# A change to a kernel

A Trainium2 kernel in Tile for eight cores. Each change is traced through the code before it is run; then its result is given, and at the end why.

## The inputs

From the reference program:

~~~python
kernel_name = 'mk_sandwich_d1_jaxref_r2_dba93c'
_drawn_inputs = setup_float32
def setup_float32(seed: int=0):
    np.random.seed(seed)
    _w = jnp.asarray
    def _L0_attn_setup():
        import math
        import jax, jax.numpy as jnp
        import numpy as np
        B, S, D, H = (2, 1024, 512, 16)
        HD = D // H
        key = jax.random.key(0)
        k1, k2, k3 = jax.random.split(key, 3)
        h = jax.random.normal(k1, (B, S, D), dtype=jnp.float32)
        Wqvk = jax.random.normal(k2, (D, 3 * D), dtype=jnp.float32) * (1.0 / math.sqrt(D))
        Wo = jax.random.normal(k3, (D, D), dtype=jnp.float32) * (1.0 / math.sqrt(D))
        return {'h': h, 'Wqvk': Wqvk, 'Wo': Wo}
    _L0_attn_in = _L0_attn_setup()
    def _L0_ffn_setup():
        import jax, jax.numpy as jnp
        import numpy as np
        B, S, D_MODEL, D_FF = (4, 1024, 512, 2048)
        def _quantum_transform(hidden, theta, w_real, w_imag):
            imag = w_imag * jnp.sin(theta + hidden * 0.1)
            quantum_phase = jnp.cos(theta) * w_real + jnp.sin(theta) * w_imag
            return hidden + quantum_phase * imag * 0.1
        key = jax.random.key(0)
        ks = jax.random.split(key, 8)
        return {'x': jax.random.normal(ks[0], (B, S, D_MODEL), dtype=jnp.float32), 'W1': jax.random.normal(ks[1], (D_MODEL, D_FF), dtype=jnp.float32) * (1.0 / np.sqrt(D_MODEL)), 'b1': jnp.zeros((D_FF,), dtype=jnp.float32), 'quantum_phases': jax.random.normal(ks[2], (D_FF,), dtype=jnp.float32) * (2.0 * np.pi), 'quantum_weights_real': jax.random.normal(ks[3], (D_FF,), dtype=jnp.float32) * 0.1, 'quantum_weights_imag': jax.random.normal(ks[4], (D_FF,), dtype=jnp.float32) * 0.1, 'W2': jax.random.normal(ks[5], (D_FF, D_MODEL), dtype=jnp.float32) * (1.0 / np.sqrt(D_FF)), 'b2': jnp.zeros((D_MODEL,), dtype=jnp.float32)}
    _L0_ffn_in = _L0_ffn_setup()
    _d = {'L0_attn_h': _L0_attn_in['h'], 'L0_attn_Wqvk': _L0_attn_in['Wqvk'], 'L0_attn_Wo': _L0_attn_in['Wo'], 'L0_ffn_W1': _L0_ffn_in['W1'], 'L0_ffn_b1': _L0_ffn_in['b1'], 'L0_ffn_quantum_phases': _L0_ffn_in['quantum_phases'], 'L0_ffn_quantum_weights_real': _L0_ffn_in['quantum_weights_real'], 'L0_ffn_quantum_weights_imag': _L0_ffn_in['quantum_weights_imag'], 'L0_ffn_W2': _L0_ffn_in['W2'], 'L0_ffn_b2': _L0_ffn_in['b2']}
    _x0 = _d['L0_attn_h']
    _d['L0_attn_h'] = jax.random.normal(jax.random.fold_in(jax.random.key(0), 1), (8, 1024, 512), dtype=_x0.dtype)
    del _x0
    return _d
def setup_float32(seed=0):
    import zlib
    import numpy as np
    out = dict(_drawn_inputs(seed))
    spreads = {'L0_ffn_b1': (0.0, 0.1), 'L0_ffn_b2': (0.0, 0.1)}
    factors = {'L0_ffn_quantum_phases': 8.0,
     'L0_ffn_quantum_weights_real': 39.4,
     'L0_ffn_quantum_weights_imag': 8.0}
    for name, (base, spread) in spreads.items():
        noise = np.random.default_rng([zlib.crc32(name.encode()), seed]).standard_normal(out[name].shape)
        drawn = base * np.exp(spread * noise) if base else spread * noise
        out[name] = jnp.asarray(drawn.astype(out[name].dtype))
    for name, factor in factors.items():
        out[name] = (out[name] * factor).astype(out[name].dtype)
    return out
def setup_inputs():
    return {k: jnp.asarray(v).astype(jnp.bfloat16) for k, v in setup_float32(0).items()}
~~~

## The kernel

This version passes the check below.

~~~python
import math
import concourse.bass as bass
import concourse.tile as tile
from concourse import mybir
from concourse.kernels.custom_comms.operand import get_peer_info
from concourse.libnrt import PhysicalAddress, logical_to_physical_core_id
BF = mybir.dt.bfloat16
F32 = mybir.dt.float32
F16 = mybir.dt.float16
ACT = mybir.ActivationFunctionType
ALU = mybir.AluOpType
S, D, H, HD, FF = 1024, 512, 16, 32, 2048
NT = S // 128
NK = D // 128
NF = FF // 128
EPS = 1e-5
SCALE = 1.0 / math.sqrt(D)
TWO_PI = 6.283185
I32, I16 = mybir.dt.int32, mybir.dt.int16
TURN = 65536.0
LIMIT = 60.0
def input_shard_spec():
    return {"L0_attn_h": (("core_a", "core_b", "hbm"), None, None)}
def kernel(tc, ins, outs):
    nc = tc.nc
    out = outs[0]
    x_d = ins["L0_attn_h"]
    with (
        tc.sbuf_pool(name="const", bufs=1) as cp,
        tc.sbuf_pool(name="act", bufs=1) as ap,
        tc.sbuf_pool(name="work", bufs=2) as wp,
        tc.sbuf_pool(name="small", bufs=6) as sp,
        tc.psum_pool(name="ps", bufs=1) as pp,
    ):
        E = mybir.EngineType
        x = ap.tile([128, NT, D], BF, name="x")
        xv = x_d[0].rearrange("(t p) d -> p t d", p=128)
        wq, wv, wk = (cp.tile([128, NK, D], BF, name=n) for n in ("wq", "wv", "wk"))
        wqv = ins["L0_attn_Wqvk"].rearrange("(k p) n -> p k n", p=128)
        wo = cp.tile([128, NK, D], BF, name="wo")
        w1 = cp.tile([128, NK, FF], BF, name="w1")
        w2 = cp.tile([128, NF, D], BF, name="w2")
        vecs = cp.tile([64, 128], BF, name="vecs")
        b2 = cp.tile([128, D], BF, name="b2")
        for t in range(4):
            (nc.sync, nc.scalar)[t % 2].dma_start(out=x[:, t, :], in_=xv[:, t, :])
        nc.sync.dma_start(out=wv[:], in_=wqv[:, :, D : 2 * D])
        nc.scalar.dma_start(out=wk[:], in_=wqv[:, :, 2 * D :])
        nc.sync.dma_start(out=wq[:], in_=wqv[:, :, 0:D])
        nc.sync.dma_start(out=x[:, 4:8, :], in_=xv[:, 4:8, :])
        for i, n in enumerate(
            ("L0_ffn_quantum_phases", "L0_ffn_quantum_weights_real", "L0_ffn_quantum_weights_imag", "L0_ffn_b1")
        ):
            nc.sync.dma_start(out=vecs[16 * i : 16 * i + 16, :], in_=ins[n].rearrange("(t p) -> t p", p=128))
        nc.sync.dma_start(out=wo[:], in_=ins["L0_attn_Wo"].rearrange("(k p) n -> p k n", p=128))
        nc.sync.dma_start(out=w1[:], in_=ins["L0_ffn_W1"].rearrange("(k p) n -> p k n", p=128))
        nc.sync.dma_start(out=w2[:], in_=ins["L0_ffn_W2"].rearrange("(k p) n -> p k n", p=128))
        nc.sync.dma_start(out=b2[:], in_=ins["L0_ffn_b2"][:].partition_broadcast(128))
        ident = cp.tile([128, 128], BF, name="ident")
        nc.vector.memset(ident[:], 1.0)
        nc.gpsimd.affine_select(
            out=ident[:], in_=ident[:], pattern=[[-1, 128]], compare_op=ALU.is_equal, fill=0.0, base=0, channel_multiplier=1
        )
        epst = cp.tile([128, 1], F32, name="epst")
        nc.vector.memset(epst[:], EPS)
        mhalf = cp.tile([128, 1], F32, name="mhalf")
        nc.vector.memset(mhalf[:], -0.5)
        v = ap.tile([128, NT, H, HD + 1], BF, name="v")
        nc.gpsimd.memset(v[:, :, :, HD : HD + 1], 1.0)
        rest = ap.tile([128, 4, D], BF, name="rest")
        nc.gpsimd.memset(rest[:], 0.0)
        o = ap.tile([128, NT, D], BF, name="o")
        warm = o[:, 0, :]
        nc.vector.memset(warm, 1.0)
        def mm_tile(dt=F32):
            t = pp.tile([128, 512], dt, name="mm", tag="mm", bufs=2)
            return t
        def low_half(i32):
            return i32.bitcast(I16).rearrange("p (n two) -> p n two", two=2)[:, :, 0]
        vt = cp.tile([128, 64], F32, name="vt")
        turns = cp.tile([128, 2, 16], F32, name="turns")
        amp = cp.tile([128, 16], F32, name="amp")
        ph, wr, wi, b1 = (vt[:, 16 * i : 16 * i + 16] for i in range(4))
        def consts():
            vt_ps = mm_tile(BF)
            nc.tensor.transpose(vt_ps[:, :64], vecs[:], ident[:64, :64])
            nc.vector.tensor_copy(vt[:], vt_ps[:, :64])
            for c in range(2):
                nc.vector.tensor_scalar(turns[:, c, :], ph, TURN / (2 * math.pi), c * TURN / 4, ALU.mult, ALU.add)
        def amplitudes():
            sc_i = cp.tile([128, 2, 16], I32, name="sc_i")
            nc.vector.tensor_copy(sc_i[:], turns[:])
            sc = cp.tile([128, 2, 16], F32, name="sc")
            sin = nc.scalar.activation(
                sc[:],
                low_half(sc_i[:].rearrange("p a b -> p (a b)")).rearrange("p (a b) -> p a b", a=2),
                ACT.Sin,
                scale=TWO_PI / TURN,
            )
            chain("sin", sin)
            tmp = cp.tile([128, 16], F32, name="tmp")
            nc.vector.tensor_mul(amp[:], sc[:, 1, :], wr)
            nc.vector.tensor_mul(tmp[:], sc[:, 0, :], wi)
            nc.vector.tensor_add(amp[:], amp[:], tmp[:])
            nc.vector.tensor_mul(amp[:], amp[:], wi)
            nc.vector.tensor_scalar(amp[:], amp[:], 0.1, None, ALU.mult)
        fill = []
        def add(cost, fn, label=None):
            fill.append((cost, fn, label))
        def capture(fn):
            at = len(fill)
            fn()
            items = fill[at:]
            del fill[at:]
            return items
        credit = [0.0]
        def run(budget):
            credit[0] += budget
            while fill and credit[0] > 0.5 * fill[0][0]:
                cost, fn, _ = fill.pop(0)
                fn()
                credit[0] -= cost
            if not fill:
                credit[0] = 0.0
        def need(label):
            while any(l == label for _, _, l in fill):
                fill.pop(0)[1]()
        def moments(src):
            st = sp.tile([128, 6], F32, name="st")
            nc.vector.bn_stats(st[:], src)
            mv = sp.tile([128, 2], F32, name="mv")
            nc.vector.bn_aggr(mv[:], st[:])
            return mv
        def stats(src):
            mv = moments(src)
            rs = sp.tile([128, 1], F32, name="rs")
            ve = sp.tile([128, 1], F32, name="ve")
            nc.gpsimd.tensor_scalar(ve[:], mv[:, 1:2], EPS, None, ALU.add)
            nc.gpsimd.tensor_tensor(rs[:], ve[:], mhalf[:], ALU.pow)
            return mv, rs
        def stats_sqrt(src):
            mv = moments(src)
            rs = sp.tile([128, 1], F32, name="rs")
            chain("sqrt", nc.scalar.activation(rs[:], mv[:, 1:2], ACT.Sqrt, bias=epst[:]))
            nc.vector.reciprocal(rs[:], rs[:])
            return mv, rs
        def normed(src, mv, rs, name, on_act=False):
            xn = wp.tile([128, D], BF, name=name, tag=name, bufs=2 if name == "yn" else 4)
            if on_act:
                nm = sp.tile([128, 1], F32, name="nm")
                nc.gpsimd.tensor_scalar(nm[:], mv[:, 0:1], rs[:], -1.0, ALU.mult, ALU.mult)
                nc.scalar.activation(xn[:], src, ACT.Identity, bias=nm[:], scale=rs[:])
            else:
                nc.vector.tensor_scalar(xn[:], src, mv[:, 0:1], rs[:], ALU.subtract, ALU.mult)
            return xn
        def transp(src, dst, on_act=False):
            ps = mm_tile(BF)
            for k in range(NK):
                nc.tensor.transpose(ps[:, k * 128 : k * 128 + 128], src[:, k * 128 : k * 128 + 128], ident[:])
            (nc.scalar.copy if on_act else nc.vector.tensor_copy)(dst, ps[:].rearrange("p (k n) -> p k n", k=NK))
        def matmuls(pairs, evac, label=None):
            def group():
                ps = mm_tile()
                for n, (lhsT, rhs) in enumerate(pairs):
                    nc.tensor.matmul(
                        ps[:], lhsT() if callable(lhsT) else lhsT, rhs, start=n == 0, stop=n == len(pairs) - 1
                    )
                evac(ps)
            add(265 * len(pairs), group, label)
        xnT = [ap.tile([128, NK, 512], BF, name=f"xnT{g}", tag=f"xnT{g}", bufs=1) for g in range(2)]
        qT = ap.tile([128, 4, S], BF, name="qT", tag="wide0", bufs=1)
        kT = ap.tile([128, 4, S], BF, name="kT", tag="wide1", bufs=1)
        def ln1(g):
            out = []
            for t in range(4):
                src = x[:, g * 4 + t, :]
                xn = normed(src, *(stats if g else stats_sqrt)(src), "xa")
                out.append(lambda xn=xn, t=t: transp(xn, xnT[g][:, :, t * 128 : t * 128 + 128], g == 0))
            return out
        top = cp.tile([128, 2, 4, 2], F32, name="top")
        def proj_qk(g, hg):
            c = hg * 128
            def evac(ps, n, dst):
                row = dst[:, hg, g * 512 : g * 512 + 512]
                (nc.scalar.copy if g == 0 and hg == 0 else nc.vector.tensor_copy)(row, ps[:])
                nc.vector.tensor_reduce(
                    out=top[:, n, hg, g : g + 1], in_=row, axis=mybir.AxisListType.X, op=ALU.max, apply_absolute_value=True
                )
            for n, (w, dst) in enumerate(((wk, kT), (wq, qT))):
                matmuls(
                    [(w[:, k, c : c + 128], xnT[g][:, k, :]) for k in range(NK)],
                    lambda ps, n=n, dst=dst: evac(ps, n, dst),
                    f"qk{g}{hg}",
                )
        def proj_v(g, t):
            matmuls(
                [(xnT[g][:, k, t * 128 : t * 128 + 128], wv[:, k, :]) for k in range(NK)],
                lambda ps: nc.scalar.copy(v[:, g * 4 + t, :, 0:HD], ps[:].rearrange("p (h e) -> p h e", h=H)),
                f"v{g}",
            )
        prev = {}
        def chain(kind, inst):
            if prev.get("kind", kind) != kind:
                prev["wall"] = prev["last"]
            if "wall" in prev:
                tc.add_manual_dep(
                    inst.ins,
                    prev["wall"].ins.name,
                    mybir.DependencyInfo(mybir.DependencyClass.NoSync, mybir.DependencyReason.DATA),
                    reason="few table switches",
                )
            prev["kind"], prev["last"] = kind, inst
        def scores(unit):
            n = len(unit)
            pt = wp.tile([128, 4, 512], BF, name="pt", tag="pt", bufs=6)
            pss = [pp.tile([128, 2, 512], F32, name="scp", tag="scp", bufs=3) for _ in range(2)]
            for c, (i, hg, tb) in enumerate(unit):
                for j in range(4):
                    nc.tensor.matmul(
                        pss[j // 2][:, j % 2, c * 128 : c * 128 + 128],
                        kT[32 * j : 32 * j + 32, hg, tb * 128 : tb * 128 + 128],
                        qT[32 * j : 32 * j + 32, hg, i * 128 : i * 128 + 128],
                        start=True,
                        stop=True,
                    )
            for half in range(2):
                ex = nc.scalar.activation(
                    pt[:, 2 * half : 2 * half + 2, : n * 128], pss[half][:, :, : n * 128], ACT.Exp, scale=SCALE
                )
                chain("exp", ex)
            for c, (i, hg, tb) in enumerate(unit):
                if i == tb:
                    dg = pt[:, :, c * 128 : c * 128 + 128]
                    nc.gpsimd.affine_select(
                        out=dg, in_=dg, pattern=[[0, 4], [1, 128]], compare_op=ALU.is_ge, fill=0.0, base=0, channel_multiplier=-1
                    )
            return pt
        def attn_out(part, where):
            po = mm_tile()
            m = len(part)
            for n, (i, hg) in enumerate(part):
                for j in range(4):
                    for tb in range(i + 1):
                        pt, c = where[i, hg, tb]
                        nc.tensor.matmul(
                            po[:, n * 132 + j * 33 : n * 132 + j * 33 + 33],
                            pt[:, j, c * 128 : c * 128 + 128],
                            v[:, tb, hg * 4 + j, :],
                            start=tb == 0,
                            stop=tb == i,
                        )
            pv = po[:, : m * 132].rearrange("p (n h e) -> p n h e", n=m, h=4)
            rc = sp.tile([128, m, 4], F32, name="rc", tag=f"rc{m}")
            nc.vector.reciprocal(rc[:], pv[:, :, :, HD])
            i, hg = part[0]
            if m == 1 or part[1][1] == hg:
                dst = o[:, i : i + m, hg * 128 : hg * 128 + 128].rearrange("p n (h e) -> p n h e", h=4)
            else:
                dst = o[:, i, hg * 128 : (hg + m) * 128].rearrange("p (n h e) -> p n h e", n=m, h=4)
            nc.vector.tensor_mul(dst, pv[:, :, :, 0:HD], rc[:].unsqueeze(3).broadcast_to([128, m, 4, HD]))
        def attention(triples, before, budget, after):
            where = {}
            late = []
            pts = []
            count = {}
            for u in range(0, len(triples) + 8, 4):
                unit = triples[u : u + 4]
                if unit:
                    for tr in unit:
                        before(*tr)
                    pts.append(scores(unit))
                    for c, tr in enumerate(unit):
                        where[tr] = (pts[-1], c)
                    late.append([(i, hg) for i, hg, tb in unit if i == tb])
                if u >= 8:
                    done = late.pop(0)
                    while done:
                        m = 1
                        if len(done) > 1 and (done[1][0] == done[0][0]) != (done[1][1] == done[0][1]):
                            m = 2
                        part, done = done[:m], done[m:]
                        need(f"v{part[-1][0] // 4}")
                        attn_out(part, where)
                        for i, _ in part:
                            count[i] = count.get(i, 0) + 1
                            if count[i] == 4:
                                after(i, pts[u // 4 - 1 :])
                run(budget(unit))
        def range_check():
            best = cp.tile([128, 2, 4], F32, name="best")
            nc.vector.tensor_tensor(best[:], top[:, :, :, 0], top[:, :, :, 1], ALU.max)
            prod = cp.tile([128, 4], F32, name="prod")
            nc.vector.tensor_mul(prod[:], best[:, 0, :], best[:, 1, :])
            nc.vector.tensor_scalar(prod[:], prod[:], 1e30, None, ALU.min)
            pm = cp.tile([128, 4, 4], BF, name="pm")
            for j in range(4):
                nc.vector.tensor_scalar(pm[:, j, :], prod[:], heads[:, j : j + 1], None, ALU.mult)
            box.append(pm)
        box = []
        def range_flag():
            pm = box[0]
            ps = mm_tile()
            nc.tensor.matmul(ps[0:1, :16], v[:, 0, 0, HD : HD + 1], pm[:].rearrange("p a b -> p (a b)"), start=True, stop=True)
            big = cp.tile([1, 1], F32, name="big")
            nc.vector.reduce_max(out=big[:], in_=ps[0:1, :16], axis=mybir.AxisListType.X)
            flag = cp.tile([1, 1], I32, name="flag")
            nc.vector.tensor_scalar(flag[:], big[:], LIMIT / SCALE, None, ALU.is_gt)
            regs.append(nc.values_load(flag[:], min_val=0, max_val=1))
        regs = []
        future = cp.tile([128, 15 * 128], BF, name="future")
        heads = cp.tile([128, 4], F32, name="heads")
        def masks():
            nc.gpsimd.memset(heads[:], 1.0)
            nc.gpsimd.affine_select(
                out=heads[:], in_=heads[:], pattern=[[-32, 4]], compare_op=ALU.is_ge, fill=0.0, base=0, channel_multiplier=1
            )
            nc.gpsimd.affine_select(
                out=heads[:], in_=heads[:], pattern=[[32, 4]], compare_op=ALU.is_ge, fill=0.0, base=31, channel_multiplier=-1
            )
        slow = cp.tile([128, 3, S], BF, name="slow")
        slow_q = cp.tile([128, 128], BF, name="slow_q")
        def exact():
            nc.gpsimd.memset(future[:], -3e38)
            nc.gpsimd.affine_select(
                out=future[:],
                in_=future[:],
                pattern=[[1, 15 * 128]],
                compare_op=ALU.is_gt,
                fill=0.0,
                base=-896,
                channel_multiplier=-1,
            )
            sc = pp.tile([128, 2, 512], F32, name="scp", tag="scp", bufs=3)
            po = mm_tile()
            flat = sc[:].rearrange("p a b -> p (a b)")
            p, pT, ks = slow[:, 0, :], slow[:, 1, :], slow[:, 2, :]
            pw = po[:].bitcast(BF)
            with tc.For_i(0, NT) as i, tc.For_i(0, 4) as hg:
                nc.vector.tensor_copy(
                    slow_q[:], qT[:, bass.ds(hg, 1), bass.ds(i * 128, 128)].rearrange("p a b -> p (a b)")
                )
                nc.vector.tensor_copy(ks, kT[:, bass.ds(hg, 1), :].rearrange("p a b -> p (a b)"))
                for j in range(4):
                    rows = slice(32 * j, 32 * j + 32)
                    for g in range(2):
                        nc.tensor.matmul(
                            sc[:, g, :], slow_q[rows, :], ks[rows, g * 512 : g * 512 + 512], start=True, stop=False
                        )
                        nc.tensor.matmul(
                            sc[:, g, :], ident[:], future[:, bass.ds(i * -128 + 896 + g * 512, 512)], start=False, stop=True
                        )
                    mx = sp.tile([128, 1], F32, name="mx", tag="mx", bufs=1)
                    nc.vector.reduce_max(out=mx[:], in_=flat, axis=mybir.AxisListType.X)
                    nc.vector.tensor_scalar(mx[:], mx[:], -SCALE, None, ALU.mult)
                    nc.scalar.activation(p, flat, ACT.Exp, bias=mx[:], scale=SCALE)
                    for tb in range(NT):
                        nc.tensor.transpose(pw[:, tb * 128 : tb * 128 + 128], p[:, tb * 128 : tb * 128 + 128], ident[:])
                    nc.vector.tensor_copy(pT, pw)
                    for tb in range(NT):
                        vv = v[:, tb, bass.ds(hg * 4 + j, 1), :].rearrange("p a b -> p (a b)")
                        nc.tensor.matmul(
                            po[:, : HD + 1], pT[:, tb * 128 : tb * 128 + 128], vv, start=tb == 0, stop=tb == NT - 1
                        )
                    rc = sp.tile([128, 1], F32, name="rcs", tag="rcs", bufs=1)
                    nc.vector.reciprocal(rc[:], po[:, HD : HD + 1])
                    nc.vector.tensor_scalar(
                        o[:, bass.ds(i, 1), bass.ds(hg * 128 + j * 32, 32)].rearrange("p a b -> p (a b)"),
                        po[:, :HD],
                        rc[:],
                        None,
                        ALU.mult,
                    )
            nc.vector.tensor_copy(rest[:], o[:, 4:8, :])
            nc.vector.memset(qT[:], 0.0)
            nc.vector.memset(v[:, :, :, 0:HD], 0.0)
        def guard(live):
            with tc.If(regs[0] != 0, preferred_fallthrough_block=False):
                exact()
                for pt in live:
                    nc.vector.memset(pt[:], 1.0)
        x1 = mine = x
        x1nT = [ap.tile([128, NK, 512], BF, name=f"x1nT{g}", tag=f"xnT{1 + g}", bufs=1) for g in range(2)]
        def post_attn(i):
            box = []
            def tr():
                box.append(wp.tile([128, NK, 128], BF, name="oT"))
                transp(o[:, i, :], box[0][:], i == 7)
            def fin(ps):
                y = wp.tile([128, D], BF, name="y")
                (nc.scalar.copy if i == 7 else nc.vector.tensor_copy)(y[:], ps[:])
                fill.insert(min(len(fill), 1), (0, lambda: norm(y), None))
            def norm(y):
                yn = normed(y[:], *stats(y[:]), "yn")
                (nc.vector if i == 7 else nc.gpsimd).tensor_add(x1[:, i, :], yn[:], x[:, i, :])
                box.append(normed(x1[:, i, :], *stats(x1[:, i, :]), "xn"))
            mms = [(lambda k=k: box[0][:, k, :], wo[:, k, :]) for k in range(NK)]
            return (
                [(280, tr, None)],
                capture(lambda: matmuls(mms, fin)),
                [(280, lambda: transp(box[1], x1nT[i // 4][:, :, (i % 4) * 128 : (i % 4) * 128 + 128], i >= 4), None)],
            )
        wide = [
            [ap.tile([128, 8, 512], BF, name=f"hb{g}_{c}", tag=f"wide{c + 2 - 2 * g}", bufs=1) for c in range(2)]
            for g in range(2)
        ]
        hb = [[wide[g][f // 8][:, f % 8, :] for f in range(NF)] for g in range(2)]
        rr = [[ap.tile([128, 512], I32, name=f"rr{f}", tag=f"rr{f % 8}", bufs=2) for f in range(NF)] for g in range(2)]
        def ffn1(g, f):
            def evac(ps):
                if f < 12 if g == 0 else f % 4 == 3:
                    nc.vector.tensor_scalar(hb[g][f], ps[:], b1[:, f : f + 1], None, ALU.add)
                else:
                    nc.scalar.activation(hb[g][f], ps[:], ACT.Identity, bias=b1[:, f : f + 1])
                nc.gpsimd.tensor_scalar(
                    rr[g][f][:], hb[g][f], 0.1 * TURN / (2 * math.pi), turns[:, 0, f : f + 1], ALU.mult, ALU.add
                )
            matmuls([(w1[:, k, f * 128 : f * 128 + 128], x1nT[g][:, k, :]) for k in range(NK)], evac, f"ffn1{g}{f // 8}")
        def ffn_act(g, f):
            s = wp.tile([128, 512], BF, name="s", tag="s", bufs=3)
            sin = nc.scalar.activation(s[:], low_half(rr[g][f][:]), ACT.Sin, scale=TWO_PI / TURN)
            chain("sin", sin)
            nc.vector.tensor_scalar(s[:], s[:], amp[:, f : f + 1], None, ALU.mult)
            nc.vector.tensor_add(hb[g][f], s[:], hb[g][f])
            nc.vector.tensor_scalar(hb[g][f], hb[g][f], 0.0, None, ALU.max)
        acc = {}
        def ffn2(i, f0, f1):
            g, t = divmod(i, 4)
            if f0 == 0:
                acc[i] = mm_tile() if i == 3 else pp.tile([128, 512], F32, name="acc", tag="scp", bufs=3)
            ps = acc[i][:]
            for f in range(f0, f1):
                nc.tensor.matmul(
                    ps, hb[g][f][:, t * 128 : t * 128 + 128], w2[:, f, :], start=f == 0, stop=f == NF - 1
                )
            if f1 == NF:
                y = wp.tile([128, D], BF, name="y")
                nc.vector.tensor_add(y[:], ps, b2[:])
                yn = normed(y[:], *(stats_sqrt if i >= 4 else stats)(y[:]), "yn")
                nc.vector.tensor_add(mine[:, i, :], yn[:], x1[:, i, :])
                gather(i)
        every = [nc.dram_tensor(f"every{i}", [8, 128, D], BF) for i in range(NT)]
        ov = out.rearrange("b (t p) d -> p b t d", p=128)
        def gather(i):
            for arm in tc.SwitchCoreId([E.Pool, E.SP], n=512):
                rank = arm.logical % 8
                base = arm.logical - rank
                def pa_of(r):
                    return PhysicalAddress.from_phys(logical_to_physical_core_id(base + r, arm.node_id_4), node_id=arm.node_id_4)
                root = pa_of(0)
                if rank == 0:
                    if i == 0:
                        cc.wait_entry_barrier(synchronizes=[])
                    nc.sync.dma_start(out=ov[:, 0, i, :], in_=mine[:, i, :])
                    inc = sum(get_peer_info(pa_of(r), root).peer_dma_mask.bit_count() for r in range(1, 8))
                    cc.wait_inc(cc.sems[i], inc, acquire=[every[i][:]])
                    nc.sync.dma_start(
                        out=out[1:8, i * 128 : i * 128 + 128, :].rearrange("b t d -> b (t d)"),
                        in_=every[i][1:8].rearrange("b t d -> b (t d)"),
                    )
                else:
                    info = get_peer_info(arm.pa, root)
                    cc.remote_dma(
                        every[i][rank],
                        mine[:, i, :],
                        remote_sem=cc.sems[i],
                        pid=root.pnc,
                        routing_id=root.rid,
                        dma_engine_mask=info.peer_dma_mask,
                    )
        with (
            tc.collective(replica_groups=[list(range(8))], shared_outs=[e[:] for e in every], sems=NT) as cc,
            tc.manual_schedule(engines={E.PE}),
        ):
            ps = mm_tile()
            for _ in range(9):
                nc.tensor.matmul(ps[:], warm[:, :128], warm, start=True, stop=True)
            turn = ln1(0)
            turn[0]()
            for t in range(4):
                if t < 3:
                    turn[t + 1]()
                proj_v(0, t)
                run(1e9)
            proj_qk(0, 0)
            run(1e9)
            junk = sp.tile([128, 1], F32, name="junk", tag="mx", bufs=1)
            chain("exp", nc.scalar.activation(junk[:], epst[:], ACT.Exp))
            turn = ln1(1)
            with tc.block(schedule_with_timeline_sim=True):
                masks()
                proj_qk(0, 1)
                for fn in turn:
                    add(280, fn)
                proj_qk(0, 2)
                proj_qk(0, 3)
                add(60, consts)
                for hg in range(4):
                    proj_qk(1, hg)
                for t in range(4):
                    if t == 2:
                        add(20, range_check, "v1")
                    proj_v(1, t)
                add(20, range_flag, "v1")
                norms = {}
                def before(i, hg, tb):
                    need(f"qk{i // 4}{hg}")
                def after(i, live):
                    if i == 3:
                        need("v1")
                        guard(live)
                        post = [post_attn(n) for n in range(4)]
                        fill.extend(post[0][0])
                        for n in range(4):
                            if n < 3:
                                fill.extend(post[n + 1][0])
                            fill.extend(post[n][1])
                            add(300, lambda: None)
                        for n in range(4):
                            add(700, lambda: None)
                            fill.extend(post[n][2])
                        for f in range(NF):
                            ffn1(0, f)
                    elif i > 3:
                        nc.vector.tensor_add(o[:, i, :], o[:, i, :], rest[:, i - 4, :])
                        tr, mm, norms[i] = post_attn(i)
                        fill[2:2] = tr
                        fill[4:4] = mm
                triples = [(i, hg, tb) for hg in range(4) for i in range(4) for tb in range(i + 1)]
                triples += [(i, hg, tb) for i in range(4, NT) for hg in range(4) for tb in range(i + 1)]
                attention(triples, before, lambda unit: 1500 if unit and unit[0][0] < 4 else 950, after)
                run(1e9)
                amplitudes()
                for f in range(NF):
                    ffn_act(0, f)
            for f in range(0, NF, 4):
                for i in range(4):
                    ffn2(i, f, f + 4)
                    if f == 8 and i < 3:
                        norms[4 + i][0][1]()
                    if f == 12 and i == 0:
                        norms[7][0][1]()
            for f in range(NF):
                ffn1(1, f)
            run(1e9)
            for f in range(NF):
                ffn_act(1, f)
            for i in range(4, 8):
                ffn2(i, 0, NF)
~~~

## The check

Each version is built for the chip and then run in the instruction-level simulator with its race detector on. The run must end, and the outputs must be finite and agree with the reference within bounds. A version can fail by a data race, a semaphore race, a deadlock, NaN or inf, wrong values, a read of memory that it has not written, or a refusal by the build. The simulator fills memory that was never written with NaN and refuses most reads of bytes that still belong to an earlier tile. Tile gives a tile its slot at its first write; tiles of one tag take their slots in the order in which the code first writes them, while other ready work may be reordered; a deadlock over slots is found when the kernel is built. The race detector takes semaphore waits and drains, with what follows from them, as order. Queue order serves between TensorE's matmuls and transposes, except in the row-tile case below; on another engine it does not order a compute instruction's write after an earlier compute instruction's read, whatever the distance. It also counts as data races, when nothing orders them, two engines on one PSUM bank and 32-partition quadrant, reads included; two matmuls from different row tiles of one tiling mode into one bank and quadrant; and two Pool instructions in which different Q7 cores both read or both write the same 16 partitions, the cores being counted from each operand's start partition. A wait on an engine's compute instruction covers its earlier compute instructions. Most reads of SBUF or PSUM bytes last written under another tensor's name are refused, padding included.

## Change 1, to the kernel above

~~~diff
--- before.py
+++ after.py
@@ -19,6 +19,7 @@
 I32, I16 = mybir.dt.int32, mybir.dt.int16
 TURN = 65536.0
 LIMIT = 60.0
+NORM_DELAY = 3000
 def input_shard_spec():
     return {"L0_attn_h": (("core_a", "core_b", "hbm"), None, None)}
 def kernel(tc, ins, outs):
@@ -67,8 +68,7 @@
         nc.vector.memset(mhalf[:], -0.5)
         v = ap.tile([128, NT, H, HD + 1], BF, name="v")
         nc.gpsimd.memset(v[:, :, :, HD : HD + 1], 1.0)
-        rest = ap.tile([128, 4, D], BF, name="rest")
-        nc.gpsimd.memset(rest[:], 0.0)
+        x1 = mine = ap.tile([128, NT, D], BF, name="x1")
         o = ap.tile([128, NT, D], BF, name="o")
         warm = o[:, 0, :]
         nc.vector.memset(warm, 1.0)
@@ -107,12 +107,6 @@
         fill = []
         def add(cost, fn, label=None):
             fill.append((cost, fn, label))
-        def capture(fn):
-            at = len(fill)
-            fn()
-            items = fill[at:]
-            del fill[at:]
-            return items
         credit = [0.0]
         def run(budget):
             credit[0] += budget
@@ -123,8 +117,18 @@
             if not fill:
                 credit[0] = 0.0
         def need(label):
-            while any(l == label for _, _, l in fill):
-                fill.pop(0)[1]()
+            for item in [f for f in fill if f[2] == label]:
+                fill.remove(item)
+                item[1]()
+        def put(delay, cost, fn):
+            at = 0
+            while at < len(fill) and delay > 0:
+                delay -= fill[at][0]
+                at += 1
+            if delay > 0:
+                fill.insert(at, (delay, lambda: None, None))
+                at += 1
+            fill.insert(at, (cost, fn, None))
         def moments(src):
             st = sp.tile([128, 6], F32, name="st")
             nc.vector.bn_stats(st[:], src)
@@ -177,19 +181,14 @@
                 xn = normed(src, *(stats if g else stats_sqrt)(src), "xa")
                 out.append(lambda xn=xn, t=t: transp(xn, xnT[g][:, :, t * 128 : t * 128 + 128], g == 0))
             return out
-        top = cp.tile([128, 2, 4, 2], F32, name="top")
         def proj_qk(g, hg):
             c = hg * 128
-            def evac(ps, n, dst):
-                row = dst[:, hg, g * 512 : g * 512 + 512]
-                (nc.scalar.copy if g == 0 and hg == 0 else nc.vector.tensor_copy)(row, ps[:])
-                nc.vector.tensor_reduce(
-                    out=top[:, n, hg, g : g + 1], in_=row, axis=mybir.AxisListType.X, op=ALU.max, apply_absolute_value=True
-                )
-            for n, (w, dst) in enumerate(((wk, kT), (wq, qT))):
+            for w, dst in ((wk, kT), (wq, qT)):
                 matmuls(
                     [(w[:, k, c : c + 128], xnT[g][:, k, :]) for k in range(NK)],
-                    lambda ps, n=n, dst=dst: evac(ps, n, dst),
+                    lambda ps, dst=dst: (nc.scalar.copy if g == 0 and hg == 0 else nc.vector.tensor_copy)(
+                        dst[:, hg, g * 512 : g * 512 + 512], ps[:]
+                    ),
                     f"qk{g}{hg}",
                 )
         def proj_v(g, t):
@@ -235,6 +234,7 @@
                         out=dg, in_=dg, pattern=[[0, 4], [1, 128]], compare_op=ALU.is_ge, fill=0.0, base=0, channel_multiplier=-1
                     )
             return pt
+        rcs = cp.tile([128, NT, H], F32, name="rcs")
         def attn_out(part, where):
             po = mm_tile()
             m = len(part)
@@ -250,27 +250,29 @@
                             stop=tb == i,
                         )
             pv = po[:, : m * 132].rearrange("p (n h e) -> p n h e", n=m, h=4)
-            rc = sp.tile([128, m, 4], F32, name="rc", tag=f"rc{m}")
-            nc.vector.reciprocal(rc[:], pv[:, :, :, HD])
             i, hg = part[0]
+            if m == 1 or part[1][1] == hg:
+                rc = rcs[:, i : i + m, hg * 4 : hg * 4 + 4]
+            else:
+                rc = rcs[:, i, hg * 4 : (hg + m) * 4].rearrange("p (n h) -> p n h", n=m)
+            nc.vector.reciprocal(rc, pv[:, :, :, HD])
             if m == 1 or part[1][1] == hg:
                 dst = o[:, i : i + m, hg * 128 : hg * 128 + 128].rearrange("p n (h e) -> p n h e", h=4)
             else:
                 dst = o[:, i, hg * 128 : (hg + m) * 128].rearrange("p (n h e) -> p n h e", n=m, h=4)
-            nc.vector.tensor_mul(dst, pv[:, :, :, 0:HD], rc[:].unsqueeze(3).broadcast_to([128, m, 4, HD]))
+            nc.vector.tensor_mul(dst, pv[:, :, :, 0:HD], rc.unsqueeze(3).broadcast_to([128, m, 4, HD]))
         def attention(triples, before, budget, after):
             where = {}
             late = []
-            pts = []
             count = {}
             for u in range(0, len(triples) + 8, 4):
                 unit = triples[u : u + 4]
                 if unit:
                     for tr in unit:
                         before(*tr)
-                    pts.append(scores(unit))
+                    pt = scores(unit)
                     for c, tr in enumerate(unit):
-                        where[tr] = (pts[-1], c)
+                        where[tr] = (pt, c)
                     late.append([(i, hg) for i, hg, tb in unit if i == tb])
                 if u >= 8:
                     done = late.pop(0)
@@ -284,46 +286,32 @@
                         for i, _ in part:
                             count[i] = count.get(i, 0) + 1
                             if count[i] == 4:
-                                after(i, pts[u // 4 - 1 :])
+                                after(i)
                 run(budget(unit))
+        ok = cp.tile([128, 2, NT * H], BF, name="ok")
         def range_check():
-            best = cp.tile([128, 2, 4], F32, name="best")
-            nc.vector.tensor_tensor(best[:], top[:, :, :, 0], top[:, :, :, 1], ALU.max)
-            prod = cp.tile([128, 4], F32, name="prod")
-            nc.vector.tensor_mul(prod[:], best[:, 0, :], best[:, 1, :])
-            nc.vector.tensor_scalar(prod[:], prod[:], 1e30, None, ALU.min)
-            pm = cp.tile([128, 4, 4], BF, name="pm")
-            for j in range(4):
-                nc.vector.tensor_scalar(pm[:, j, :], prod[:], heads[:, j : j + 1], None, ALU.mult)
-            box.append(pm)
-        box = []
+            flat = rcs[:].rearrange("p a b -> p (a b)")
+            nc.vector.tensor_scalar(ok[:, 0, :], flat, math.exp(-LIMIT), None, ALU.is_ge)
+            nc.vector.tensor_scalar(ok[:, 1, :], flat, math.exp(LIMIT), None, ALU.is_le)
+            nc.vector.tensor_tensor(ok[:, 0, :], ok[:, 0, :], ok[:, 1, :], ALU.mult)
         def range_flag():
-            pm = box[0]
             ps = mm_tile()
-            nc.tensor.matmul(ps[0:1, :16], v[:, 0, 0, HD : HD + 1], pm[:].rearrange("p a b -> p (a b)"), start=True, stop=True)
-            big = cp.tile([1, 1], F32, name="big")
-            nc.vector.reduce_max(out=big[:], in_=ps[0:1, :16], axis=mybir.AxisListType.X)
+            nc.tensor.matmul(ps[0:1, :128], v[:, 0, 0, HD : HD + 1], ok[:, 0, :], start=True, stop=True)
+            least = cp.tile([1, 1], F32, name="least")
+            nc.vector.tensor_reduce(out=least[:], in_=ps[0:1, :128], axis=mybir.AxisListType.X, op=ALU.min)
             flag = cp.tile([1, 1], I32, name="flag")
-            nc.vector.tensor_scalar(flag[:], big[:], LIMIT / SCALE, None, ALU.is_gt)
-            regs.append(nc.values_load(flag[:], min_val=0, max_val=1))
-        regs = []
-        future = cp.tile([128, 15 * 128], BF, name="future")
-        heads = cp.tile([128, 4], F32, name="heads")
-        def masks():
-            nc.gpsimd.memset(heads[:], 1.0)
+            nc.vector.tensor_scalar(flag[:], least[:], 127.5, None, ALU.is_lt)
+            return flag
+        def exact():
+            work = [wp.tile([128, 4, 512], BF, name="pt", tag="pt", bufs=6) for _ in range(2)]
+            p, pT = (work[0][:, 2 * n : 2 * n + 2, :].rearrange("p a b -> p (a b)") for n in range(2))
+            future = work[1][:].rearrange("p a b -> p (a b)")[:, : 15 * 128]
+            slow_q = work[1][:].rearrange("p a b -> p (a b)")[:, 15 * 128 :]
+            ks = slow_k[:]
+            nc.gpsimd.memset(future, -3e38)
             nc.gpsimd.affine_select(
-                out=heads[:], in_=heads[:], pattern=[[-32, 4]], compare_op=ALU.is_ge, fill=0.0, base=0, channel_multiplier=1
-            )
-            nc.gpsimd.affine_select(
-                out=heads[:], in_=heads[:], pattern=[[32, 4]], compare_op=ALU.is_ge, fill=0.0, base=31, channel_multiplier=-1
-            )
-        slow = cp.tile([128, 3, S], BF, name="slow")
-        slow_q = cp.tile([128, 128], BF, name="slow_q")
-        def exact():
-            nc.gpsimd.memset(future[:], -3e38)
-            nc.gpsimd.affine_select(
-                out=future[:],
-                in_=future[:],
+                out=future,
+                in_=future,
                 pattern=[[1, 15 * 128]],
                 compare_op=ALU.is_gt,
                 fill=0.0,
@@ -333,11 +321,10 @@
             sc = pp.tile([128, 2, 512], F32, name="scp", tag="scp", bufs=3)
             po = mm_tile()
             flat = sc[:].rearrange("p a b -> p (a b)")
-            p, pT, ks = slow[:, 0, :], slow[:, 1, :], slow[:, 2, :]
             pw = po[:].bitcast(BF)
             with tc.For_i(0, NT) as i, tc.For_i(0, 4) as hg:
                 nc.vector.tensor_copy(
-                    slow_q[:], qT[:, bass.ds(hg, 1), bass.ds(i * 128, 128)].rearrange("p a b -> p (a b)")
+                    slow_q, qT[:, bass.ds(hg, 1), bass.ds(i * 128, 128)].rearrange("p a b -> p (a b)")
                 )
                 nc.vector.tensor_copy(ks, kT[:, bass.ds(hg, 1), :].rearrange("p a b -> p (a b)"))
                 for j in range(4):
@@ -361,7 +348,7 @@
                         nc.tensor.matmul(
                             po[:, : HD + 1], pT[:, tb * 128 : tb * 128 + 128], vv, start=tb == 0, stop=tb == NT - 1
                         )
-                    rc = sp.tile([128, 1], F32, name="rcs", tag="rcs", bufs=1)
+                    rc = sp.tile([128, 1], F32, name="rce", tag="rce", bufs=1)
                     nc.vector.reciprocal(rc[:], po[:, HD : HD + 1])
                     nc.vector.tensor_scalar(
                         o[:, bass.ds(i, 1), bass.ds(hg * 128 + j * 32, 32)].rearrange("p a b -> p (a b)"),
@@ -370,41 +357,88 @@
                         None,
                         ALU.mult,
                     )
-            nc.vector.tensor_copy(rest[:], o[:, 4:8, :])
-            nc.vector.memset(qT[:], 0.0)
-            nc.vector.memset(v[:, :, :, 0:HD], 0.0)
-        def guard(live):
-            with tc.If(regs[0] != 0, preferred_fallthrough_block=False):
+            turned = sc[:, 0, :].bitcast(BF)[:, :512]
+            oT, y, yn = p[:, :512], p[:, 512:], pT[:, :512]
+            quarters = "p (k n) -> p k n"
+            def flip(src, dst):
+                for k in range(NK):
+                    nc.tensor.transpose(turned[:, k * 128 : k * 128 + 128], src[:, k * 128 : k * 128 + 128], ident[:])
+                nc.vector.tensor_copy(dst, turned.rearrange(quarters, k=NK))
+            for g in range(2):
+                with tc.For_i(0, 4) as t:
+                    row = lambda a, at: a[:, bass.ds(at, 1), :].rearrange("p a b -> p (a b)")
+                    flip(row(o, t + 4 * g), oT.rearrange(quarters, k=NK))
+                    for k in range(NK):
+                        nc.tensor.matmul(
+                            sc[:, 1, :], oT[:, k * 128 : k * 128 + 128], wo[:, k, :], start=k == 0, stop=k == NK - 1
+                        )
+                    nc.vector.tensor_copy(y, sc[:, 1, :])
+                    mv, rs = stats(y)
+                    nc.vector.tensor_scalar(yn, y, mv[:, 0:1], rs[:], ALU.subtract, ALU.mult)
+                    nc.vector.tensor_add(row(x1, t + 4 * g), yn, row(x, t + 4 * g))
+                    nc.vector.tensor_copy(y, row(x1, t + 4 * g))
+                    mv, rs = stats(y)
+                    nc.vector.tensor_scalar(yn, y, mv[:, 0:1], rs[:], ALU.subtract, ALU.mult)
+                    nc.vector.tensor_copy(row(xn, t), yn)
+                    if g == 0:
+                        flip(yn, x1nT[0][:, :, bass.ds(t * 128, 128)])
+            for c in range(2):
+                with tc.For_i(0, 8) as f:
+                    for k in range(NK):
+                        nc.tensor.matmul(
+                            sc[:, 1, :],
+                            w1[:, k, bass.ds(f * 128 + c * 1024, 128)],
+                            x1nT[0][:, k, :],
+                            start=k == 0,
+                            stop=k == NK - 1,
+                        )
+                    ff = bass.ds(f + 8 * c, 1)
+                    dst = wide[0][c][:, bass.ds(f, 1), :].rearrange("p a b -> p (a b)")
+                    nc.vector.tensor_scalar(dst, sc[:, 1, :], b1[:, ff], None, ALU.add)
+                    nc.vector.tensor_scalar(
+                        rr[:, ff, :].rearrange("p a b -> p (a b)"),
+                        dst,
+                        0.1 * TURN / (2 * math.pi),
+                        turns[:, 0, ff],
+                        ALU.mult,
+                        ALU.add,
+                    )
+        slow_k = cp.tile([128, S], BF, name="slow_k")
+        def guard(flag):
+            reg = nc.values_load(flag[:], min_val=0, max_val=1)
+            with tc.If(reg != 0, preferred_fallthrough_block=False):
                 exact()
-                for pt in live:
-                    nc.vector.memset(pt[:], 1.0)
-        x1 = mine = x
         x1nT = [ap.tile([128, NK, 512], BF, name=f"x1nT{g}", tag=f"xnT{1 + g}", bufs=1) for g in range(2)]
+        xn = cp.tile([128, 4, D], BF, name="xn")
+        def turn2(i):
+            transp(xn[:, i % 4, :], x1nT[i // 4][:, :, (i % 4) * 128 : (i % 4) * 128 + 128], i >= 4)
+            if i == 3:
+                for f in range(NF):
+                    ffn1(0, f)
         def post_attn(i):
-            box = []
+            oT = wp.tile([128, NK, 128], BF, name="oT")
             def tr():
-                box.append(wp.tile([128, NK, 128], BF, name="oT"))
-                transp(o[:, i, :], box[0][:], i == 7)
-            def fin(ps):
+                transp(o[:, i, :], oT[:], i == 7)
+            def mm():
+                ps = mm_tile()
+                for k in range(NK):
+                    nc.tensor.matmul(ps[:], oT[:, k, :], wo[:, k, :], start=k == 0, stop=k == NK - 1)
                 y = wp.tile([128, D], BF, name="y")
                 (nc.scalar.copy if i == 7 else nc.vector.tensor_copy)(y[:], ps[:])
-                fill.insert(min(len(fill), 1), (0, lambda: norm(y), None))
-            def norm(y):
                 yn = normed(y[:], *stats(y[:]), "yn")
                 (nc.vector if i == 7 else nc.gpsimd).tensor_add(x1[:, i, :], yn[:], x[:, i, :])
-                box.append(normed(x1[:, i, :], *stats(x1[:, i, :]), "xn"))
-            mms = [(lambda k=k: box[0][:, k, :], wo[:, k, :]) for k in range(NK)]
-            return (
-                [(280, tr, None)],
-                capture(lambda: matmuls(mms, fin)),
-                [(280, lambda: transp(box[1], x1nT[i // 4][:, :, (i % 4) * 128 : (i % 4) * 128 + 128], i >= 4), None)],
-            )
+                mv, rs = stats(x1[:, i, :])
+                nc.vector.tensor_scalar(xn[:, i % 4, :], x1[:, i, :], mv[:, 0:1], rs[:], ALU.subtract, ALU.mult)
+                if i < 4:
+                    put(NORM_DELAY, 280, lambda: turn2(i))
+            put(300, 280, tr)
+            put(1400, 1060, mm)
         wide = [
             [ap.tile([128, 8, 512], BF, name=f"hb{g}_{c}", tag=f"wide{c + 2 - 2 * g}", bufs=1) for c in range(2)]
             for g in range(2)
         ]
         hb = [[wide[g][f // 8][:, f % 8, :] for f in range(NF)] for g in range(2)]
-        rr = [[ap.tile([128, 512], I32, name=f"rr{f}", tag=f"rr{f % 8}", bufs=2) for f in range(NF)] for g in range(2)]
+        rr = ap.tile([128, NF, 512], I32, name="rr")
         def ffn1(g, f):
             def evac(ps):
                 if f < 12 if g == 0 else f % 4 == 3:
@@ -412,12 +446,12 @@
                 else:
                     nc.scalar.activation(hb[g][f], ps[:], ACT.Identity, bias=b1[:, f : f + 1])
                 nc.gpsimd.tensor_scalar(
-                    rr[g][f][:], hb[g][f], 0.1 * TURN / (2 * math.pi), turns[:, 0, f : f + 1], ALU.mult, ALU.add
+                    rr[:, f, :], hb[g][f], 0.1 * TURN / (2 * math.pi), turns[:, 0, f : f + 1], ALU.mult, ALU.add
                 )
             matmuls([(w1[:, k, f * 128 : f * 128 + 128], x1nT[g][:, k, :]) for k in range(NK)], evac, f"ffn1{g}{f // 8}")
         def ffn_act(g, f):
             s = wp.tile([128, 512], BF, name="s", tag="s", bufs=3)
-            sin = nc.scalar.activation(s[:], low_half(rr[g][f][:]), ACT.Sin, scale=TWO_PI / TURN)
+            sin = nc.scalar.activation(s[:], low_half(rr[:, f, :]), ACT.Sin, scale=TWO_PI / TURN)
             chain("sin", sin)
             nc.vector.tensor_scalar(s[:], s[:], amp[:, f : f + 1], None, ALU.mult)
             nc.vector.tensor_add(hb[g][f], s[:], hb[g][f])
@@ -487,7 +521,6 @@
             chain("exp", nc.scalar.activation(junk[:], epst[:], ACT.Exp))
             turn = ln1(1)
             with tc.block(schedule_with_timeline_sim=True):
-                masks()
                 proj_qk(0, 1)
                 for fn in turn:
                     add(280, fn)
@@ -497,37 +530,20 @@
                 for hg in range(4):
                     proj_qk(1, hg)
                 for t in range(4):
-                    if t == 2:
-                        add(20, range_check, "v1")
                     proj_v(1, t)
-                add(20, range_flag, "v1")
-                norms = {}
                 def before(i, hg, tb):
                     need(f"qk{i // 4}{hg}")
-                def after(i, live):
-                    if i == 3:
-                        need("v1")
-                        guard(live)
-                        post = [post_attn(n) for n in range(4)]
-                        fill.extend(post[0][0])
-                        for n in range(4):
-                            if n < 3:
-                                fill.extend(post[n + 1][0])
-                            fill.extend(post[n][1])
-                            add(300, lambda: None)
-                        for n in range(4):
-                            add(700, lambda: None)
-                            fill.extend(post[n][2])
-                        for f in range(NF):
-                            ffn1(0, f)
-                    elif i > 3:
-                        nc.vector.tensor_add(o[:, i, :], o[:, i, :], rest[:, i - 4, :])
-                        tr, mm, norms[i] = post_attn(i)
-                        fill[2:2] = tr
-                        fill[4:4] = mm
-                triples = [(i, hg, tb) for hg in range(4) for i in range(4) for tb in range(i + 1)]
+                triples = [(i, hg, tb) for p in (0, 2) for hg in range(4) for i in (p, p + 1) for tb in range(i + 1)]
                 triples += [(i, hg, tb) for i in range(4, NT) for hg in range(4) for tb in range(i + 1)]
-                attention(triples, before, lambda unit: 1500 if unit and unit[0][0] < 4 else 950, after)
+                attention(triples, before, lambda unit: 1500 if unit and unit[0][0] < 4 else 950, post_attn)
+                range_check()
+                run(1500)
+                flag = range_flag()
+                later = fill[-2:]
+                del fill[-2:]
+                run(1e9)
+                guard(flag)
+                fill.extend(later)
                 run(1e9)
                 amplitudes()
                 for f in range(NF):
@@ -536,9 +552,9 @@
                 for i in range(4):
                     ffn2(i, f, f + 4)
                     if f == 8 and i < 3:
-                        norms[4 + i][0][1]()
+                        turn2(4 + i)
                     if f == 12 and i == 0:
-                        norms[7][0][1]()
+                        turn2(7)
             for f in range(NF):
                 ffn1(1, f)
             run(1e9)
~~~

### Trace

1. The diff in order.
   - `NORM_DELAY = 3000` is added. `rest` is replaced by a separate `x1` tile [128, 8, 512].
   - `capture` is removed. `need` now runs only the items with its label, and `put` inserts into `fill` by accumulated cost.
   - `top` and its reductions go. `rcs` [128, 8, 16] keeps the reciprocals, and `ok`, `range_check` and `range_flag` use them.
   - `exact` is rewritten over `pt` tiles, `slow_k`, `x1`, `xn`, `wide[0]` and `rr`. `guard` loads the register.
   - `post_attn` now builds `tr` and `mm` and places them with `put`. `turn2` reads `xn`. `rr` becomes one tile of 16 × 2 KiB per partition.
   - The triples are reordered by row pairs, and `guard` moves behind the attention with `later = fill[-2:]`.

2. `x1`: `post_attn` writes it at `tensor_add(x1[:, i, :], yn[:], x[:, i, :])`, and `ffn2` reads it for the same i. Separate tiles for input and result leave no overwrite of `x`. This closes if every `mm` runs correctly.

3. `need`: can a `qk1` group now run before the transposes that fill `xnT[1]`? The list starts as qk01 ×2 (1060 each), four turns (280 each), qk02 ×2, qk03 ×2, consts (60), eight qk1, four v1, with credit 0. Unit 0 is (0,0,0), (1,0,0), (1,0,1), (0,1,0), so both qk01 items are taken by label. Then `run(1500)` runs the turns: 1220, 940, 660, 380. `xnT[1]` is therefore filled at unit 0, and qk1 is first called for at unit 10. Closed.

4. `rcs`: each (i, hg) part writes `rcs[:, i, hg*4 : hg*4+4]`, and the m = 2 forms write consecutive rows or head groups. All 128 columns are written before `range_check()`, which follows `attention`. Values are positive denominators' reciprocals, and `ok`, a product of two compares, is 0 or 1. The matmul contracts 128 partitions of ones from `v`, against 127.5. Closed.

5. `put`: it stops at the first item at which the accumulated cost reaches the delay. `post_attn` relies on `put(300, 280, tr)` landing ahead of `put(1400, 1060, mm)`. If one head item costs at least 1400, both calls stop at position 1, and the later insertion lands in front of the earlier. Does such an item exist? Groups cost 1060, but `put` itself adds padding of the whole remaining delay when the list is short: `fill.insert(at, (delay, lambda: None, None))`. With 3000 that can exceed 1400, so the list must be run by hand. An item runs when `credit[0] > 0.5 * fill[0][0]`.

6. Units 1 to 4.
   - Unit 1: qk02 goes by label; 1880, qk03 twice, −240.
   - Unit 2: 1260, consts 1200, qk10a 140.
   - Unit 3: 1640, qk10b 580, qk11a −480.
   - Unit 4 pops the diagonals (1,2), (0,3), (1,3), so rows 0 and 1 reach four. The list becomes [11b, tr1, tr0, mm1, 12a, mm0, 12b, 13a, 13b, v×4]. Credit 1020, 11b, −40.

   Here the order is sound: each `tr` precedes its `mm`, and two `oT` tiles fit the two slots.

7. Units 5 to 9.
   - Unit 5: 1460, tr1 1180, tr0 900, mm1 −160; turn2(1) goes behind three items, without padding.
   - Unit 6: 1340, 12a, 280.
   - Unit 7: 1780, mm0 720 (turn2(0) goes in behind 13b), 12b −340.
   - Unit 8: 1160, turn2(1) 880, 13a −180.
   - Unit 9: 1320, 13b 260, turn2(0) −20.

8. Units 10 to 12, with budget 950.
   - Unit 10 pops (3,2), (2,3); row 2 is complete: [va, tr2, vb, mm2, vc, vd]. Credit 930, va, −130.
   - Unit 11 pops (3,3); row 3 gives [tr2, vb, tr3, mm3, mm2, vc, vd]. Credit 820, tr2 540, vb (540 > 530) −520.
   - Unit 12: 430, tr3 150; mm3 needs more than 530.

9. Units 13 to 15.
   - Unit 13 pops (4,0); `need("v1")` removes vc and vd uncharged, leaving [mm3, mm2]. Credit 1100, mm3, 40. Inside mm3, `put(3000, 280, turn2(3))` sees only [mm2], so 1940 remains and becomes padding: [mm2, pad 1940, turn2(3)].
   - Unit 14 pops (4,1). Credit 990, mm2, −70. Its `put` leaves [pad 1940, turn2(3), pad 780, turn2(2)].
   - Unit 15 pops (4,2). Credit 880; the pad needs more than 970 and stays.

10. Unit 16 covers triples 64 to 67 and pops unit 14, triples 56 to 59, which holds (4,3). `count[4]` is 4, so `post_attn(4)` runs before this unit's `run`. `put(300, 280, tr)`: 300 − 1940 is negative, at = 1, giving [pad, tr4, ...]. `put(1400, 1060, mm)`: 1400 − 1940 is negative, at = 1, giving [pad, mm4, tr4, ...]. The pair is reversed. Then credit 1830 removes the pad, −110.

11. Unit 17: credit 840 > 530, so mm4 is issued while tr4 is still in the list. It executes `nc.tensor.matmul(ps[:], oT[:, k, :], wo[:, k, :], ...)`. The only writer of this row's `oT` is `transp(o[:, i, :], oT[:], i == 7)` inside `tr4`, later in program order. A dependency tracker can only order a read behind writes already issued, so there is no wait to insert. The tile takes its slot at its first write, which has not come; the bytes there are unwritten under this tile, or belong to rows 2 and 3. The old code enclosed the pair as list pieces in order, with `box[0]` created by `tr`; that structure left with the removed block.

12. Could the hand count be off by a phase? The tightest comparisons are 540 against 530 and 880 against 970; both use integer costs fixed by `265 * len(pairs)`, 280, 60, 1500 and 950, so they are exact Python arithmetic at build time, the same for every core and data set.

13. Remaining places. `rr` as one tile needs 32 KiB per partition, as the sixteen slots of 2 KiB did before. `later = fill[-2:]` may take other items than row 7's pair; that matters only if `exact()` is taken. `xn[:, 0, :]` is overwritten by mm4, and turn2(0) was issued at unit 9, so that reuse is ordered.

14. Weighing: the reversed pair for row 4 is met on every schedule, since it lies in program order. The expectation is that the matmul's read of `oT` is refused as a read of a tile not yet written. If it were let through, wrong values from an earlier row's transpose would follow.

Verdict before the run: it reads memory that it has not written, or goes out of bounds (chance of passing: 4 in 100).

### Result

The version deadlocked.

~~~text
concourse.bass_interp.DeadlockException: Deadlock detected!
Tile x1nT0_156 (needed by I-830, InstTensorCopy from kernel.py::164) is waiting for a slot of tag 'xnT1' of pool 'act' (bufs=1); all of that tag's slots are held by xnT1_150.
Tile mm_907 (needed by I-908, InstMatmult from kernel.py::245) is waiting for a slot of tag 'mm' (without tag= or offset=, a tile's tag is its name) of pool 'ps' (bufs=2); all of that tag's slots are held by mm_825, mm_880.
If the tiles on a line above must be live at the same time, raise bufs= for their tag or give some of them another tag.
Core 0, ins I-909, InstMatmult from kernel.py::245 deadlocked waiting for instruction I-908, InstMatmult from kernel.py::245 to start in instruction I-909
Core 0, ins I-910, InstMatmult from kernel.py::245 deadlocked waiting for instruction I-909, InstMatmult from kernel.py::245 to start in instruction I-910
Core 0, ins I-915, InstMatmult from kernel.py::245 deadlocked waiting for instruction I-914, InstMatmult from kernels/tile_own_9
~~~

## Trying a fix

`x1nT[0]` has `tag=f"xnT{1 + g}"`, the single slot of `xnT[1]`. `turn2(1)` runs at unit 8 and `turn2(0)` at unit 9, before the four v1 groups that still read `xnT1_150`. So the copy I-830 waits. Its mm_825 and, likely, `turn2(0)`'s mm_880 stay held; I-908 in `attn_out` needs mm_907, and the v1 matmuls stand behind it on TensorE. The message is cut after that. The change set this off by dropping `need("v1")` ahead of `post_attn`. Tag `xnT{g}` gives a slot whose readers are already issued, without space. Steps 10 and 11 found row 4's reversed pair: inserting `mm` first keeps `tr` ahead. With that order `fill[-2:]` would be mm7 and the last ffn1, splitting row 7 round `guard`; it becomes `fill[-1:]`.

~~~diff
--- before.py
+++ after.py
@@ -409,5 +409,5 @@
             with tc.If(reg != 0, preferred_fallthrough_block=False):
                 exact()
-        x1nT = [ap.tile([128, NK, 512], BF, name=f"x1nT{g}", tag=f"xnT{1 + g}", bufs=1) for g in range(2)]
+        x1nT = [ap.tile([128, NK, 512], BF, name=f"x1nT{g}", tag=f"xnT{g}", bufs=1) for g in range(2)]
         xn = cp.tile([128, 4, D], BF, name="xn")
         def turn2(i):
@@ -432,6 +432,6 @@
                 if i < 4:
                     put(NORM_DELAY, 280, lambda: turn2(i))
+            put(1400, 1060, mm)
             put(300, 280, tr)
-            put(1400, 1060, mm)
         wide = [
             [ap.tile([128, 8, 512], BF, name=f"hb{g}_{c}", tag=f"wide{c + 2 - 2 * g}", bufs=1) for c in range(2)]
@@ -540,6 +540,6 @@
                 run(1500)
                 flag = range_flag()
-                later = fill[-2:]
-                del fill[-2:]
+                later = fill[-1:]
+                del fill[-1:]
                 run(1e9)
                 guard(flag)
~~~

All readers of `xnT[0]` are issued by unit 1 and those of `xnT[1]` by unit 13, before the new tenants' first writes. Recounted, each `tr` precedes its `mm`, at most two `oT` tiles live at once, turn2(2) precedes turn2(3), and ffn1 follows both. SBUF shrinks by 4 KiB per partition. The remaining risk is a fault hidden by the deadlock, most of all in the rewritten `exact` arm, which is built though probably not taken. Chance of passing: 77 in 100.

The patched version deadlocked.

~~~text
concourse.bass_interp.DeadlockException: Deadlock detected!
Tile x1nT0_156 (needed by I-873, InstTensorCopy from kernel.py::164) is waiting for a slot of tag 'xnT0' of pool 'act' (bufs=1); all of that tag's slots are held by xnT0_149.
Tile mm_907 (needed by I-908, InstMatmult from kernel.py::245) is waiting for a slot of tag 'mm' (without tag= or offset=, a tile's tag is its name) of pool 'ps' (bufs=2); all of that tag's slots are held by mm_868, mm_880.
If the tiles on a line above must be live at the same time, raise bufs= for their tag or give some of them another tag.
Core 0, ins I-909, InstMatmult from kernel.py::245 deadlocked waiting for instruction I-908, InstMatmult from kernel.py::245 to start in instruction I-909
Core 0, ins I-910, InstMatmult from kernel.py::245 deadlocked waiting for instruction I-909, InstMatmult from kernel.py::245 to start in instruction I-910
[cut]
~~~

### A second try, on top of the first

The first try removed the wait on xnT1_150, but its choice of slot fell short: x1nT0_156 now waits for xnT0_149. I-873 is `turn2(1)`'s copy; mm_868 and likely `turn2(0)`'s mm_880 stay held, so I-908 cannot get mm_907. The message is cut after that. In the recount every reader of `xnT[0]` is issued by unit 1, so unissued readers do not explain the hold. What sets this tile apart is that `ln1(0)` first wrote it before `tc.block`, while `turn2` asks for the slot inside it. Likely such a tile gives its slot back only after the block. One repair is to give `x1nT[0]` a slot without an earlier tenant: tag xnT2. `x1nT[1]`, first written by `turn2(4)` behind the block, can follow `xnT[1]` on tag xnT1: `xnT{2 - g}`.

~~~diff
--- before.py
+++ after.py
@@ -409,5 +409,5 @@
             with tc.If(reg != 0, preferred_fallthrough_block=False):
                 exact()
-        x1nT = [ap.tile([128, NK, 512], BF, name=f"x1nT{g}", tag=f"xnT{g}", bufs=1) for g in range(2)]
+        x1nT = [ap.tile([128, NK, 512], BF, name=f"x1nT{g}", tag=f"xnT{2 - g}", bufs=1) for g in range(2)]
         xn = cp.tile([128, 4, D], BF, name="xn")
         def turn2(i):
~~~

`x1nT[0]` now waits for no tenant, so I-873 can run and free its mm slot. The v1 groups read `xnT[1]` by unit 13, long before `x1nT[1]` is first written behind the block. The three tags xnT0 to xnT2 take the same 12 KiB as in the change, whose allocation was accepted. What remains is a fault further on, in `guard`, the `exact` arm or slots that cross the block. Chance of passing: 77 in 100.

The patched version passed the check.

The pass confirms that `x1nT[0]` on tag xnT2 ends the deadlock; on a chip the patched version was not run. The patch cures the fault for the check. The release rule of try 2 stays an inference, and neither the swapped `put` calls nor `fill[-1:]` was run alone. The latter leaves one item instead of two behind `guard`.

## Why change 1 failed

A tile's slot is released only after all its accesses, and `manual_schedule` keeps TensorE in code order. A first write that asks for the slot ahead of the holder's last reader there can therefore close a cycle once both `mm` slots are stuck. The former kernel had the same tag; `need("v1")` in `after` ran every remaining reader of `xnT[1]` before any post item entered `fill`.

The second deadlock points to a further rule: readers issued in time were not enough for a holder first written before `tc.block` and read again inside it. Its slot was not given back inside the block, likely because such a tile is released only behind it. Being written before the block is not enough by itself: `mm` tiles written and read wholly before it do give their slots to tiles inside. The former kernel kept clear of this as well, since its holder, `xnT[1]`, is first written inside the block. A slot without an earlier tenant depends on neither rule.

On a chip. The build stops while the instructions are being ordered, so no program exists and nothing reaches a chip.

The trace in hindsight. No step visited the `x1nT` tag line. Step 3 asked only who fills `xnT[1]` and closed without asking who takes its slot next. Step 7 scheduled the transposed write for row 1 ahead of 13a, and step 9 has v1 groups run later still. With `bufs=1`, those numbers already showed a first write ahead of the old tile's readers. Step 1 did not list the removal of `after` with its `need("v1")`. Step 12 left out 580 against 530 at unit 3, which is tighter than 880 against 970; the counts do not change by it.

The counts of steps 6 to 11 recheck against the code, so mm4 ahead of tr4 follows from them, but it was not run: ordering stopped first. Step 14 said that it is met on every schedule, though no schedule gets past the slot cycle at unit 10, and the reversal lies at units 16 and 17. The patched version does not have that fault: `tr` is inserted after `mm` with the smaller delay, so it always lands ahead of it. Step 13 left `later` open. Counted on, `fill[-2:]` holds `mm7` and the last `ffn1` in the change's own order of the two `put` calls as well as in the swapped one. So the change already split `mm7` from its transpose round `guard`, and `mm7` would use a stale `oT` if `exact()` were taken.

To carry over. When a change moves a tile's first write earlier in a queue of deferred work, find the tiles sharing its tag and the holder whose slot it must take. Check that no reader of that holder stands, on an engine kept in code order, behind work that waits for this write. Check also whether the holder was first written outside the block that asks for its slot and is still read inside it. A removed drain such as `need("v1")` may have been what guaranteed the order.
